# A change to a kernel

A Trainium2 kernel in raw Bass. Each change is traced through the code before it is run; then its result is given, and at the end why.

## The inputs

The reference program's inputs, by name, type and shape:

~~~text
x: float32 [8, 2048, 64]
adj: int32 [2048, 2048]
L0_gnn_W: float32 [64, 64]
L0_gnn_a: float32 [128, 2048]
L1_gnn_Wh: float32 [4, 64, 64]
L1_gnn_bh: float32 [4, 64]
L1_gnn_Wo: float32 [64, 256]
L1_gnn_bo: float32 [64]
L1_gnn_gamma: float32 [64]
L1_gnn_beta: float32 [64]
L2_gnn_weight: float32 [64, 64]
L2_gnn_a: float32 [128, 1]
L3_gnn_W: float32 [64, 64]
L3_gnn_a: float32 [128]
~~~

## The kernel

This version passes the check below. Parts that the changes do not touch are left out, as marked.

~~~python
import concourse.bass as bass
from concourse import mybir
from contextlib import ExitStack
F32 = mybir.dt.float32
F32R = mybir.dt.float32r
BF16 = mybir.dt.bfloat16
I32 = mybir.dt.int32
ALU = mybir.AluOpType
ACT = mybir.ActivationFunctionType
X_AXIS = mybir.AxisListType.X
B, N, D = 8, 2048, 64
P = 128
NB = N // P
H = 4
BANK = 512
NC = N // BANK
HALF = N // 2
MASKED = -1.0e30
EMPTY = -1.0e29
EPS = 1e-5
SIDE_AT = 2
UNITS = 7
GAT2, ADD1, ADD2 = H, H + 1, H + 2
SLOPES = {ADD1: 0.01, ADD2: 0.2}
CH = NB // NC
RING = 3
PROJ = {GAT2: 0, 0: 1, 1: 0, 2: 1, 3: 0}
class Row:
    def __init__(self, unit, t, hn, k):
        self.unit, self.t, self.hn, self.k = unit, t, hn, k
        self.gat = unit <= GAT2
class Segment:
    def __init__(self, units, gap, carried, ahead, tasks):
# ... lines 34 to 37 left out
        if ahead:
            units = units + [(GAT2, 2)]
        for n, (unit, hn) in enumerate(units):
            if n and (gap == "all" or (gap == "last" and n == len(units) - 1)):
                self.rows += [None] * 3
            self.starts.append(len(self.rows))
            for t in range(NB if k < self.blocks else 2):
                row = Row(unit, t, hn, k)
                row.slot = 1 if k == self.blocks - 1 and k % RING == 0 else (k % self.blocks) % RING
                row.nth = n_gat if row.gat else n_add
                row.copier, row.count = [], []
                for q in range(NC):
                    by_dve = not row.gat and q % 2 == 1
                    row.copier.append("dve" if by_dve else "act")
                    row.count.append(dve_tiles if by_dve else act_tiles)
                    dve_tiles, act_tiles = dve_tiles + by_dve, act_tiles + (not by_dve)
                self.rows.append(row)
                n_gat, n_add, k = n_gat + row.gat, n_add + (not row.gat), k + 1
        blocks = [r for r in self.rows if r]
        for row in blocks:
            before = [r.k for r in blocks[:row.k] if r.slot == row.slot]
            row.slot_user = before[-1] if before else row.k - RING
            row.before = blocks[row.k - 1] if row.k else None
        own = [r for r in blocks if r.k < self.blocks]
        self.gats = sum(r.gat for r in own)
        self.adds = len(own) - self.gats
        self.act_tiles = sum(r.copier.count("act") for r in own)
        self.dve_tiles = sum(r.copier.count("dve") for r in own)
        self.steps = range(self.first, len(self.rows) + (0 if ahead else 2))
        for step, name, unit, c in tasks:
            self.tasks.setdefault(step, []).append((name, unit, c))
        assert all(k in ("before", "after") or k in self.steps for k in self.tasks), self.tasks.keys()
    def row(self, step):
        return self.rows[step] if 0 <= step < len(self.rows) else None
    def tally(self, *names):
        return sum(name in names for tasks in self.tasks.values() for name, _, _ in tasks)
def prologue():
    tasks = [("before", name, 0, c) for name in ("xn",) for c in range(NC)]
    tasks += [("before", name, 0, c) for c in range(NC) for name in ("proj", "hn")]
    for u in range(H - 1):
        for c in range(NC):
            tasks += [(NB * u + 2 + 3 * c, "proj", u + 1, c), (NB * u + 3 + 3 * c, "hn", u + 1, c)]
    tasks += [(NB * H + 2, name, GAT2, c) for c in range(NC) for name in ("z0", "z1", "proj", "hn")]
    return Segment([(0, 1), (1, 2), (2, 1), (3, 2)], "last", False, True, tasks)
def main_loop():
    tasks = []
    a1, h1, h2, h3, a2 = (NB * n for n in range(2, 7))
    for c in range(NC):
        n = CH * c
        tasks += [(2 + 3 * c, "xn", 0, c), (3 + 3 * c, "proj", 0, c), (4 + 3 * c, "hn", 0, c)]
        tasks += [(6 + n, "lna", GAT2, c), (9 + n, "lnb", GAT2, c), (11 + n, "lnc", GAT2, c)]
        tasks += [(14 + n, "xt", ADD1, c), (15 + n, "h", ADD1, c), (16 + n, "r", ADD1, c)]
        p1, n1 = ((17, 21), (25, 29), (30, 31), (a1 + 1, a1 + 3))[c]
        tasks += [(p1, "proj", 1, c), (n1, "hn", 1, c)]
        tasks += [(h1 + 2 + 2 * c, "ra", ADD1, c), (h1 + 5 + 2 * c, "rb", ADD1, c)]
        tasks += [(h1 + 2 * c, "proj", 2, c), (h1 + 1 + 2 * c, "hn", 2, c)]
        tasks += [(h1 + 8 + 3 * c, "xt", ADD2, c), (h1 + 9 + 3 * c, "h", ADD2, c), (h1 + 10 + 3 * c, "r", ADD2, c)]
        tasks += [(h2 + 4 + 2 * c, "proj", 3, c), (h2 + 5 + 2 * c, "hn", 3, c)]
        z = (h3 + 7, h3 + 11, a2 + 5, a2 + 9)[c]
        tasks += [(z, "z0", GAT2, c), (z + 1, "z1", GAT2, c)]
        m = (a2 + 1, a2 + 3, a2 + 7, a2 + 11)[c]
        tasks += [(m, "proj", GAT2, c), (m + 1, "hn", GAT2, c)]
        tasks += [(h3 + 4 + n, "close", h3 + n + 3, c), (a2 + 3 + n, "open", a2 + n + 3, c)]
        ra, rb = (a2 + 6 + n, a2 + 8 + n) if c < NC - 1 else ("after", "after")
        tasks += [(ra, "ra", ADD2, c), (rb, "rb", ADD2, c)]
    return Segment([(GAT2, 2), (0, 1), (ADD1, 0), (1, 2), (2, 1), (3, 2), (ADD2, 0)], None, True, True, tasks)
def epilogue():
    tasks = []
    a1, a2 = NB + 3, 2 * (NB + 3)
    for c in range(NC):
        n = CH * c
        tasks += [(min(n + 6 + m, a1 - 1), name, GAT2, c) for m, name in enumerate(("lna", "lnb", "lnc"))]
        tasks += [(min(n + 9 + m, a1 - 1), name, ADD1, c) for m, name in enumerate(("xt", "h", "r"))]
        tasks += [(min(a1 + n + 6 + m, a2 - 1), name, ADD1, c) for m, name in enumerate(("ra", "rb"))]
        tasks += [(min(a1 + n + 8 + m, a2 - 1), name, ADD2, c) for m, name in enumerate(("xt", "h"))]
        tasks += [(a2 - 1, "r", ADD2, c), (a1 + n + 3, "close", NB + n + 3, c)]
        ra, rb = (a2 + 6 + n, a2 + 7 + n) if c < NC - 1 else ("after", "after")
        tasks += [(ra, "ra", ADD2, c), (rb, "rb", ADD2, c)]
    return Segment([(GAT2, 2), (ADD1, 0), (ADD2, 1)], "all", True, False, tasks)
PROLOGUE, LOOP, EPILOGUE = prologue(), main_loop(), epilogue()
class Count:
    def __init__(self, sem, each):
        self.sem, self.each, self.n, self.batch = sem, each, 0, None
    def value(self, n=None):
        n = self.n if n is None else n
        return n if self.batch is None else self.batch * self.each + n
def enter_loop(counts, b):
    for c in counts:
        c.batch, c.start = b, c.n
def leave_loop(counts):
    for c in counts:
        assert c.n - c.start == c.each, (c.sem, c.n - c.start, c.each)
        c.batch, c.n = None, c.start + (B - 1) * c.each
def run_segments(eng, counts, run):
    run(PROLOGUE)
    with eng.Fori(0, B - 1) as b:
        enter_loop(counts, b)
        run(LOOP)
        leave_loop(counts)
    run(EPILOGUE)
def drain_link(eng):
    eng.drain()
def stand_alone_wait(eng, sem, value, gates):
    eng.wait_ge(sem, value)
    eng.sem_inc(gates, 1)
def norm_start(nc, dve, x, sq, sums, var, groups, var_ready):
    drain_link(dve)
    nc.vector.tensor_reduce(sums, x, axis=X_AXIS, op=ALU.add)
    drain_link(dve)
    nc.vector.scalar_tensor_tensor(out=x, in0=spread(sums, groups), scalar=-1.0 / D, in1=x,
                                   op0=ALU.mult, op1=ALU.add)
    drain_link(dve)
    nc.vector.tensor_tensor(sq, x, x, ALU.mult)
    drain_link(dve)
    nc.vector.tensor_reduce(var, sq, axis=X_AXIS, op=ALU.add)
    drain_link(dve)
    nc.vector.tensor_scalar(var, var, 1.0 / D, EPS, ALU.mult, ALU.add).then_inc(var_ready, 1)
def spread(v, groups):
    return v.unsqueeze(2).to_broadcast([P, groups, D])
def gated_sum_layer(nc, x, xt, adj, w, at, x1, mask, ident, half_power, diag, out_sem):
    BD = B * D
    PAIRS = B // 2
    JOUTER = 4
    ACCS = 5
    ctx = ExitStack()
    with ctx:
        def sb(name, shape, dt):
            return ctx.enter_context(nc.sbuf_tensor(name, shape, dt))
        def ps(name):
            return ctx.enter_context(nc.psum_tensor(name, [P, BANK], F32))
        def sem(name):
            return ctx.enter_context(nc.semaphore(name))
        xtp = sb("xtp", [P, PAIRS, N + 1], F32)
        w2 = sb("w2", [P, P], F32)
        hn = sb("hn", [P, NB, BD], F32)
        parts = sb("parts", [P, 3, NB, BD], BF16)
        rest = sb("rest", [P, 2, BD], F32)
# ... lines 175 to 211 left out
        def _(sp):
            sp.wait_ge(cleared, 2)
            sp.dma_start(w2[0:D, 0:D], w).then_inc(w_in, 16)
            sp.dma_start(w2[D:P, D:P], w).then_inc(w_in, 16)
            for pair in range(PAIRS):
                sp.dma_start(xtp[:, pair, 2:], xt[pair, :, 1:]).then_inc(xt_in, 16)
            for k in range(NB):
                for half in range(2):
                    if k >= 1:
                        sp.wait_ge(adj_used, 2 * k + half - 1)
                    sp.dma_start(adjb[:, half, :], adj[k * P:(k + 1) * P, half * HALF:(half + 1) * HALF])\
                      .then_inc(adj_in[half], 16)
        @block.gpsimd
        def _(pool):
# ... lines 226 to 233 left out
            for k in range(NB):
                pool.wait_ge(var_ready, k + 1)
                nc.gpsimd.tensor_tensor(st[:, 2, :], st[:, 1, :], half_power[:, 0:B],
                                        ALU.pow).then_inc(pow_done, 1)
        @block.tensor
        def _(pe):
            pe.wait_ge(w_in, 32)
            pe.wait_ge(xt_in, 16 * PAIRS)
            pe.wait_ge(id_ready, 4)
            for k in range(NB):
                if k >= 1:
                    pe.wait_ge(hn_copied, k)
                for pair in range(PAIRS):
                    last = nc.tensor.matmul(ph[:, pair * P:(pair + 1) * P],
                                            xtp[:, pair, 1 + k * P:1 + (k + 1) * P], w2[:],
                                            start=True, stop=True)
# ... lines 250 to 252 left out
                for pair in range(PAIRS):
                    last = nc.tensor.matmul(pshift[:, pair * P:(pair + 1) * P],
                                            xtp[:, pair, k * P:(k + 1) * P], w2[:],
                                            start=True, stop=True)
                last.then_inc(hs_ready, 1)
                pe.wait_ge(hn_copied, k + 1)
                last = nc.tensor.matmul(psum[:], ones[:], hn[:, k, :], start=(k == 0), stop=(k == NB - 1))
            last.then_inc(sum_ready, 1)
            for j in range(NB):
                pe.wait_ge(adj_used, 2 * j + 2)
                pe.wait_ge(parts_ready, j + 1)
                for i in range(JOUTER):
                    for part in range(3):
                        last = nc.tensor.matmul(acc[i][:], mask[:, j, i * P:(i + 1) * P],
                                                parts[:, part, j, :], start=(j == 0 and part == 0),
                                                stop=(j == NB - 1 and part == 2))
                    if j == NB - 1:
                        last.then_inc(acc_ready, 1)
            for i in range(JOUTER, NB):
                if i >= ACCS:
                    pe.wait_ge(acc_read, i - ACCS + 1)
                for j in range(NB):
                    for part in range(3):
                        last = nc.tensor.matmul(acc[i % ACCS][:], mask[:, j, i * P:(i + 1) * P],
                                                parts[:, part, j, :], start=(j == 0 and part == 0),
                                                stop=(j == NB - 1 and part == 2))
                last.then_inc(acc_ready, 1)
        @block.scalar
        def _(act):
# ... lines 282 to 284 left out
            for k in range(NB):
                act.wait_ge(h_ready, k + 1)
                nc.scalar.copy(hn[:, k, :], ph[:]).then_inc(hn_copied, 1)
                act.wait_ge(hs_ready, k + 1)
                nc.scalar.copy(parts[:, 0, k, :], pshift[:]).then_inc(part1, 1)
# ... lines 290 to 304 left out
        def _(dve):
            for k in range(NB):
                for half in range(2):
                    dve.wait_ge(adj_in[half], 16 * (k + 1))
                    nc.vector.tensor_scalar(mask[:, k, half * HALF:(half + 1) * HALF], adjb[:, half, :], 0,
                                            None, ALU.is_gt).then_inc(adj_used, 1)
                dve.wait_ge(part1, k + 1)
                r = rest[:, k % 2, :]
# ... lines 313 to 319 left out
            for i in range(NB):
# ... lines 321 to 330 left out
                nc.vector.tensor_tensor(t2[:].rearrange("p (b d) -> p b d", b=B),
                                        acc[i % ACCS][:].rearrange("p (b d) -> p b d", b=B), a2,
                                        ALU.mult).then_inc(acc_read, 1)
                drain_link(dve)
                nc.vector.tensor_tensor(t, t, t2[:], ALU.add)
# ... lines 336 to 349 left out
                dve.wait_ge(pow_done, i + 1)
                nc.vector.tensor_tensor(t3, t3, spread(st[:, 2, :], B), ALU.mult).then_inc(x1_ready, 1)
            for k in range(NB):
                nc.vector.tensor_scalar(mask[:, k, :], mask[:, k, :], -1.0, -MASKED, ALU.add, ALU.mult)
# ... lines 354 to 358 left out
def diagonal_blocks(mask):
    return bass.AP(mask[:].tensor, 0, [[NB * N, P], [N + P, NB], [1, P]])
def attention_layers(nc, x1, out, whd, bh, wod, bo, gamma, beta, w2, a2, w3, a3,
                     mask, ident, half_power, diag):
    ctx = ExitStack()
    with ctx:
        def sb(name, shape, dt):
            return ctx.enter_context(nc.sbuf_tensor(name, shape, dt))
        def sem(name):
            return ctx.enter_context(nc.semaphore(name))
# ... lines 369 to 379 left out
        hn = [sb(f"hn{i}", [P, NB, D], F32) for i in range(3)]
        rows = sb("rows", [P, RING, N], F32)
        sr = sb("sr", [P, N], F32)
        pt = sb("pt", [P, 2, N], F32)
        nm = sb("nm", [P, NB, 2], F32)
        rs = sb("rs", [P, NB], F32)
        rc = sb("rc", [P, NB], F32)
# ... lines 387 to 400 left out
        pss = ctx.enter_context(nc.psum_tensor("pss", [P, N], F32))
        tp = [ctx.enter_context(nc.psum_tensor(f"tp{i}", [P, BANK], F32)) for i in range(2)]
        po = ctx.enter_context(nc.psum_tensor("po", [P, BANK], F32))
        px = ctx.enter_context(nc.psum_tensor("px", [P, BANK], F32))
# ... lines 405 to 436 left out
        pv_ready = sem("pv_ready")
        out_read = sem("out_read")
# ... lines 439 to 441 left out
        CONSTS = 10
        ROWS = LOOP.blocks
        TASKS = LOOP.tally
        @block.sync
        def _(sp):
# ... lines 447 to 463 left out
            with sp.Fori(0, B - 1) as b:
                stand_alone_wait(sp, xn_psum, b * NC + 2 * NC, gates)
                sp.dma_start(xin[:], x1[bass.ds(b + 2, 1)].rearrange("o (k p) d -> p (o k) d", p=P))\
                  .then_inc(xin_in, 16)
                dst = out[bass.ds(b, 1)].rearrange("o (k p) d -> p (o k) d", p=P)
                for c in range(NC):
                    blocks = slice(c * CH, (c + 1) * CH)
                    stand_alone_wait(sp, x_done, b * NC + c + 1, gates)
                    sp.dma_start(dst[:, blocks, :], xb[:, blocks, :]).then_inc(x_out, 16)
                stand_alone_wait(sp, x_out, b * (16 * NC) + 16 * NC, gates)
                sp.dma_start(xb[:], x1[bass.ds(b + 1, 1)].rearrange("o (k p) d -> p (o k) d", p=P))\
                  .then_inc(xb_in, 16)
            dst = out[B - 1].rearrange("(k p) d -> p k d", p=P)
            for c in range(NC):
                blocks = slice(c * CH, (c + 1) * CH)
                sp.wait_ge(x_done, (B - 1) * NC + c + 1)
                sp.dma_start(dst[:, blocks, :], xb[:, blocks, :]).then_inc(x_out, 16)
            sp.wait_ge(x_out, B * 16 * NC)
            sp.wait_ge(xin_in, 16 * (B + 1))
        @block.gpsimd
        def _(pool):
# ... lines 485 to 490 left out
            counts = (norms, sr_c, tr_c, read_c, mr_c, diag_c)
            def wait(count, n=None):
                stand_alone_wait(pool, count.sem, count.value(n), gates)
            def run_task(segment, name, unit, c):
                blocks = slice(c * CH, (c + 1) * CH)
                if name in ("lna", "lnb", "ra"):
                    norms.n += 1
                    wait(norms)
                    nc.gpsimd.tensor_tensor(st[:, 2, blocks], st[:, 1, blocks], half_power[:, 0:CH], ALU.pow)\
                      .then_inc(pow_done, 1)
                elif name == "r":
                    sr_c.n += 1
                elif name in ("close", "open"):
                    last = [r for r in segment.rows if r and r.k == unit][0]
                    if last.gat:
                        wait(read_c, read_c.n + 2 * last.k + 2)
                    else:
                        wait(mr_c, mr_c.n + last.nth + 1)
                    view = diagonal_blocks(mask)[:, blocks, :]
                    nc.gpsimd.tensor_tensor(view, view, diag[:, blocks, :],
                                            ALU.add if name == "close" else ALU.subtract).then_inc(diag_set, 1)
                    diag_c.n += 1
            def mask_row(row):
                if row.t == 0:
                    wait(sr_c)
                if row.unit == ADD2 and row.t % CH == 0:
                    wait(diag_c)
                wait(tr_c, tr_c.n + NC * (row.slot_user + 1))
                nc.gpsimd.tensor_tensor(rows[:, row.slot, :], sr[:], mask[:, row.t, :], ALU.add)\
                  .then_inc(mr_ready, 1)
            def run_segment(segment):
                for task in segment.tasks.get("before", ()):
                    run_task(segment, *task)
                for s in segment.steps:
                    row = segment.row(s + 1)
                    if row and not row.gat and row.t > 0:
                        mask_row(row)
                    for task in segment.tasks.get(s, ()):
                        run_task(segment, *task)
                    if row and not row.gat and row.t == 0:
                        mask_row(row)
                for task in segment.tasks.get("after", ()):
# ... lines 533 to 538 left out
            run_segments(pool, counts, run_segment)
        @block.tensor
        def _(pe):
            xin_c = Count(xin_in, 16)
# ... lines 543 to 547 left out
            h2_c = Count(h2_ready, TASKS("proj"))
            hn_c = Count(hn_ready, TASKS("hn", "h"))
            lr_c = Count(lr_ready, TASKS("h"))
            sr_c = Count(sr_ready, TASKS("r"))
            read_c = Count(scores_read, ROWS * 2)
            exp_c = Count(exp_ready, ROWS)
            copied = {"act": Count(pt_act, LOOP.act_tiles), "dve": Count(pt_dve, LOOP.dve_tiles)}
            out_c = Count(out_read, ROWS)
            counts = (xin_c, xr_c, xn_c, xt_c, z_c, zt_c, h2_c, hn_c, lr_c, sr_c, read_c, exp_c, copied["act"],
                      copied["dve"], out_c)
            px_reader = [None]
            def wait(count, n=None):
                stand_alone_wait(pe, count.sem, count.value(n), gates)
            def wait_copy(row, q):
                count = copied[row.copier[q]]
                wait(count, count.n + row.count[q] + 1)
            def px_free():
                if px_reader[0] is not None:
                    wait(px_reader[0])
            def px_used(count):
                count.n += 1
                px_reader[0] = count
            def run_task(name, unit, c):
                cols = slice(c * BANK, (c + 1) * BANK)
                if name == "xn":
# ... lines 573 to 576 left out
                    for q in range(CH):
                        last = nc.tensor.transpose(px[0:D, q * P:(q + 1) * P], xin[:, c * CH + q, :], ident[:])
                    last.then_inc(xn_psum, 1)
                    px_used(xn_c)
                elif name == "xt":
# ... lines 582 to 584 left out
                    for q in range(CH):
                        last = nc.tensor.transpose(px[0:D, q * P:(q + 1) * P], xb[:, c * CH + q, :], ident[:])
                    last.then_inc(xt_psum, 1)
                    px_used(xt_c)
                elif name in ("z0", "z1"):
# ... lines 590 to 594 left out
                    for q in range(CH):
                        last = nc.tensor.transpose(px[:, q * P:(q + 1) * P],
                                                   z[:, c * CH + q, k * P:(k + 1) * P], ident[:])
                    last.then_inc(zt_psum, 1)
                    px_used(zt_c)
                elif name == "proj":
                    px_free()
                    if unit == GAT2:
                        wait(zt_c)
                        for k in range(2):
                            last = nc.tensor.matmul(px[:], wo[:, k, :], zt[:, c % 2, k, :],
                                                    start=(k == 0), stop=(k == 1))
                    else:
                        wait(xn_c)
                        last = nc.tensor.matmul(px[:], wh[:, unit, :], xt[:, cols], start=True, stop=True)
                    last.then_inc(proj_psum, 1)
                    px_used(h2_c)
                elif name == "hn":
                    px_free()
                    for q in range(CH):
                        last = nc.tensor.transpose(px[:, q * D:(q + 1) * D], hf[:, q * P:(q + 1) * P],
                                                   ident[D:P, D:P])
                    last.then_inc(hn_psum, 1)
                    px_used(hn_c)
                elif name == "h":
                    px_free()
                    wait(xt_c)
                    for q in range(CH):
                        last = nc.tensor.matmul(px[:, q * (D + 2):(q + 1) * (D + 2)], xc[:, q * P:(q + 1) * P],
                                                wl[:, unit - ADD1, :], start=True, stop=True)
                    last.then_inc(hn_psum, 1)
                    px_used(lr_c)
                    hn_c.n += 1
                elif name == "r":
                    px_free()
                    wait(lr_c)
                    for q in range(CH):
                        k = c * CH + q
                        last = nc.tensor.transpose(px[:, q * P:(q + 1) * P],
                                                   rt[:, k:k + 1].to_broadcast([P, P]), ident[:])
                    last.then_inc(right_psum, 1)
                    px_used(sr_c)
            def dot_products(row):
                i, rows_t = PROJ[row.unit], slice(row.t * P, (row.t + 1) * P)
                if row.t == 0:
                    wait(h2_c)
                for half in range(2):
                    if row.k:
                        wait(read_c, read_c.n + 2 * (row.k - 1) + half + 1)
                    for c in range(half * NC // 2, (half + 1) * NC // 2):
                        cols = slice(c * BANK, (c + 1) * BANK)
                        moving = ha[i][:, cols]
                        nc.tensor.matmul(pss[:, cols], ha[i][:, rows_t], moving, start=True, stop=False)
                        last = nc.tensor.matmul(pss[:, cols], hb[i][:, rows_t], moving, start=False, stop=True)
                    last.then_inc(scores_ready, 1)
            def run_segment(segment):
                for task in segment.tasks.get("before", ()):
                    run_task(*task)
                for s in segment.steps:
                    row, turned, summed = (segment.row(s - n) for n in range(3))
                    if row and row.gat:
                        dot_products(row)
                    if row and row.t == 0:
                        wait(hn_c)
                    for q in range(NC):
                        if q == (0 if row and not row.gat else SIDE_AT):
                            for task in segment.tasks.get(s, ()):
                                run_task(*task)
                        if turned:
                            if q == 0:
                                wait(exp_c, exp_c.n + turned.k + 1)
                            if q >= 2:
                                wait_copy(turned, q - 2)
                            elif turned.k:
                                wait_copy(turned.before, q + 2)
                            for r in range(CH):
                                jb = CH * q + r
                                last = nc.tensor.transpose(tp[q % 2][:, r * P:(r + 1) * P],
                                                           rows[:, turned.slot, jb * P:(jb + 1) * P], ident[:])
                            last.then_inc(tr_ready, 1)
                        if summed:
                            if q == 0:
                                wait_copy(summed, NC - 2)
                                wait_copy(summed, NC - 1)
                                if summed.k or out_c.n:
                                    wait(out_c, out_c.n + summed.k)
                            for jb in range(CH * q, CH * (q + 1)):
                                last = nc.tensor.matmul(po[:, 0:D], pt[:, summed.k % 2, jb * P:(jb + 1) * P],
                                                        hn[summed.hn][:, jb, :], start=(jb == 0),
                                                        stop=(jb == NB - 1))
                            if q == NC - 1:
                                last.then_inc(pv_ready, 1)
                for task in segment.tasks.get("after", ()):
                    run_task(*task)
                exp_c.n += segment.blocks
                out_c.n += segment.blocks
                read_c.n += 2 * segment.blocks
                copied["act"].n += segment.act_tiles
                copied["dve"].n += segment.dve_tiles
            pe.wait_ge(const_in, 16 * CONSTS)
            pe.wait_ge(slopes_set, 1)
            run_segments(pe, counts, run_segment)
        @block.scalar
        def _(act):
            xn_c = Count(xn_psum, TASKS("xn"))
            xt_c = Count(xt_psum, TASKS("xt"))
            zt_c = Count(zt_psum, TASKS("z0", "z1"))
            proj_c = Count(proj_psum, TASKS("proj"))
            hn_c = Count(hn_psum, TASKS("hn", "h"))
            right_c = Count(right_psum, TASKS("r"))
            sr_c = Count(sr_ready, TASKS("r"))
            lr_c = Count(lr_ready, TASKS("h"))
            read_c = Count(scores_read, ROWS * 2)
            tr_c = Count(tr_ready, ROWS * NC)
            pv_c = Count(pv_ready, ROWS)
            counts = (xn_c, xt_c, zt_c, proj_c, hn_c, right_c, sr_c, lr_c, read_c, tr_c, pv_c)
            def wait(count, n=None):
                stand_alone_wait(act, count.sem, count.value(n), gates)
            def next_of(count):
                count.n += 1
                wait(count)
            def run_task(name, unit, c):
                cols = slice(c * BANK, (c + 1) * BANK)
                blocks = slice(c * CH, (c + 1) * CH)
                if name == "xn":
                    next_of(xn_c)
                    nc.scalar.copy(xt[:, cols], px[0:D, :]).then_inc(xn_ready, 1)
                elif name == "xt":
                    next_of(xt_c)
                    nc.scalar.copy(xc[:], px[0:D, :]).then_inc(xt_ready, 1)
                elif name in ("z0", "z1"):
                    next_of(zt_c)
                    nc.scalar.copy(zt[:, c % 2, int(name[1]), :], px[:]).then_inc(zt_ready, 1)
                elif name == "proj":
                    i = PROJ[unit]
                    next_of(proj_c)
                    nc.scalar.copy(ha[i][0:D, cols], px[0:D, :])
                    nc.scalar.copy(hb[i][D:P, cols], px[D:P, :])
                    nc.scalar.copy(hf, px[D:P, :]).then_inc(h1_ready, 1)
                elif name == "hn":
                    next_of(hn_c)
                    nc.scalar.copy(hn[hn_of(unit)][:, blocks, :],
                                   px[:, 0:CH * D].rearrange("p (k d) -> p k d", d=D)).then_inc(hn_ready, 1)
                elif name == "h":
                    next_of(hn_c)
                    lr_c.n += 1
                    nc.scalar.copy(hn[hn_of(unit)][:, blocks, :],
                                   px[:, 0:CH * (D + 2)].rearrange("p (k d) -> p k d", d=D + 2)[:, :, 0:D])\
                      .then_inc(hn_ready, 1)
                elif name == "r":
                    next_of(right_c)
                    sr_c.n += 1
                    nc.scalar.mul(sr[:, cols], px[:], SLOPES[unit]).then_inc(sr_ready, 1)
            where = [None]
            def hn_of(unit):
                return [r.hn for r in where[0].rows if r and r.unit == unit][0]
            def copy_tile(row, q):
                if not row or row.copier[q] != "act":
                    return
                if q == 0 and (row.k >= 2 or pv_c.n):
                    wait(pv_c, pv_c.n + row.k - 1)
                wait(tr_c, tr_c.n + NC * row.k + q + 1)
                nc.scalar.copy(pt[:, row.k % 2, q * BANK:(q + 1) * BANK], tp[q % 2][:]).then_inc(pt_act, 1)
            def lift_row(row):
                slope = SLOPES[row.unit]
                if row.t == 0:
                    wait(lr_c)
                    wait(sr_c)
                for half in range(2):
                    cols = slice(half * HALF, (half + 1) * HALF)
                    wait(read_c, read_c.n + 2 * (row.k - 1) + half + 1)
                    nc.scalar.activation(pss[:, cols], sr[:, cols], ACT.Relu, scale=(1.0 - slope) / slope,
                                         bias=ls[:, row.unit - ADD1, row.t:row.t + 1]).then_inc(lift_ready, 1)
            def run_segment(segment):
                where[0] = segment
                for task in segment.tasks.get("before", ()):
                    run_task(*task)
                for s in segment.steps:
                    row, turned, following = segment.row(s), segment.row(s - 1), segment.row(s + 1)
                    additive = any(r and not r.gat for r in (row, following))
                    copy_tile(turned, 0)
                    copy_tile(turned, 1)
                    if additive:
                        for task in segment.tasks.get(s, ()):
                            run_task(*task)
                    if following and not following.gat:
                        lift_row(following)
                    if row:
                        wait(read_c, read_c.n + 2 * row.k + 2)
                        nc.scalar.activation(rows[:, row.slot, :], rows[:, row.slot, :], ACT.Exp, scale=-1.0,
                                             bias=nm[:, row.t, 1:2], accum_out=rs[:, row.t:row.t + 1])\
                          .then_inc(exp_ready, 1)
                    if not additive:
                        for task in segment.tasks.get(s, ()):
                            run_task(*task)
                    copy_tile(turned, 2)
                    copy_tile(turned, 3)
                for task in segment.tasks.get("after", ()):
                    run_task(*task)
                read_c.n += 2 * segment.blocks
                tr_c.n += NC * segment.blocks
                pv_c.n += segment.blocks
            run_segments(act, counts, run_segment)
        @block.vector
        def _(dve):
            h1_c = Count(h1_ready, TASKS("proj"))
            hn_c = Count(hn_ready, TASKS("hn", "h"))
            xb_c = Count(xb_in, 16)
            pow_c = Count(pow_done, TASKS("lna", "lnb", "ra"))
            diag_c = Count(diag_set, TASKS("open", "close"))
            scores_c = Count(scores_ready, LOOP.gats * 2)
            lift_c = Count(lift_ready, LOOP.adds * 2)
            mr_c = Count(mr_ready, LOOP.adds)
            tr_c = Count(tr_ready, ROWS * NC)
            pv_c = Count(pv_ready, ROWS)
            counts = (h1_c, hn_c, xb_c, pow_c, diag_c, scores_c, lift_c, mr_c, tr_c, pv_c)
            def wait(count, n=None):
                stand_alone_wait(dve, count.sem, count.value(n), gates)
            def next_of(count):
                count.n += 1
                wait(count)
            def each(v):
                return v[:].unsqueeze(1).to_broadcast([P, CH, D])
            def run_task(name, unit, c):
                cols = slice(c * BANK, (c + 1) * BANK)
                blocks = slice(c * CH, (c + 1) * CH)
                yc, xbc, sq = y[:, blocks, :], xb[:, blocks, :], tmp[:]
                sums, var, rstd = (st[:, n, blocks] for n in range(3))
                if name == "proj":
                    i = PROJ[unit]
                    next_of(h1_c)
                    nc.vector.tensor_tensor(ha[i][D:P, cols], px[D:P, :], hb[i][D:P, cols].bitcast(F32),
                                            ALU.subtract)
                    nc.vector.tensor_tensor(hb[i][0:D, cols], px[0:D, :], ha[i][0:D, cols].bitcast(F32),
                                            ALU.subtract).then_inc(h2_ready, 1)
                elif name == "hn":
                    hn_c.n += 1
                elif name == "h":
                    next_of(hn_c)
                    pair = px[:, 0:CH * (D + 2)].rearrange("p (k d) -> p k d", d=D + 2)
                    nc.vector.tensor_scalar(ls[:, unit - ADD1, blocks].unsqueeze(2), pair[:, :, D:D + 1],
                                            1.0 - SLOPES[unit], None, ALU.mult)
                    nc.vector.tensor_copy(rt[:, blocks].unsqueeze(2), pair[:, :, D + 1:D + 2])\
                      .then_inc(lr_ready, 1)
                elif name == "lna":
                    drain_link(dve)
                    nc.vector.scalar_tensor_tensor(out=yc, in0=yc, scalar=0.2, in1=yc, op0=ALU.mult,
                                                   op1=ALU.max)
                    norm_start(nc, dve, yc, sq, sums, var, CH, var_ready)
                elif name == "lnb":
                    next_of(pow_c)
                    nc.vector.tensor_tensor(yc, yc, spread(rstd, CH), ALU.mult)
                    drain_link(dve)
                    nc.vector.tensor_tensor(yc, yc, each(gam), ALU.mult)
                    drain_link(dve)
                    nc.vector.tensor_tensor(yc, yc, each(bet), ALU.add)
                    if c == 0:
                        xb_c.n += 16
                        wait(xb_c)
                    drain_link(dve)
                    nc.vector.tensor_tensor(xbc, xbc, yc, ALU.add)
                    norm_start(nc, dve, xbc, sq, sums, var, CH, var_ready)
                elif name in ("lnc", "rb"):
                    next_of(pow_c)
                    drain_link(dve)
                    nc.vector.tensor_tensor(xbc, xbc, spread(rstd, CH), ALU.mult)\
                      .then_inc(x_done if unit == ADD2 else x_ready, 1)
                elif name == "ra":
                    drain_link(dve)
                    nc.vector.tensor_tensor(xbc, xbc, yc, ALU.add)
                    norm_start(nc, dve, xbc, sq, sums, var, CH, var_ready)
            def masked_scores(row):
                if row.gat:
                    if row.slot_user >= 0 or tr_c.n:
                        wait(tr_c, tr_c.n + NC * (row.slot_user + 1))
                else:
                    wait(mr_c, mr_c.n + row.nth + 1)
                for half in range(2):
                    cols = slice(half * HALF, (half + 1) * HALF)
                    scores = rows[:, row.slot, cols]
                    count = scores_c if row.gat else lift_c
                    wait(count, count.n + 2 * row.nth + half + 1)
                    nc.vector.tensor_tensor_reduce(
                        out=scores, in0=pss[:, cols], in1=mask[:, row.t, cols] if row.gat else scores,
                        scale=-1.0, scalar=(-2 * MASKED if half == 0 else nm[:, row.t, 0:1]),
                        op0=ALU.add, op1=ALU.min, accum_out=nm[:, row.t, half:half + 1]).then_inc(scores_read, 1)
                    if half == 0:
                        drain_link(dve)
            def copy_tile(row, q):
                if not row or row.copier[q] != "dve":
                    return
                if q == 1:
                    wait(pv_c, pv_c.n + row.k - 1)
                wait(tr_c, tr_c.n + NC * row.k + q + 1)
                nc.vector.tensor_copy(pt[:, row.k % 2, q * BANK:(q + 1) * BANK], tp[q % 2][:]).then_inc(pt_dve, 1)
            def divide(row):
                t, unit = row.t, row.unit
                wait(pv_c, pv_c.n + row.k + 1)
                nc.vector.reciprocal(rc[:, t:t + 1], rs[:, t:t + 1])
                drain_link(dve)
                if row.gat:
                    dst, bias = (z[:, t, unit * D:(unit + 1) * D], bhs[:, unit, :]) if unit < H else \
                                (y[:, t, :], bos[:])
                    nc.vector.scalar_tensor_tensor(out=dst, in0=po[:, 0:D], scalar=rc[:, t:t + 1], in1=bias,
                                                   op0=ALU.mult, op1=ALU.add).then_inc(out_read, 1)
                else:
                    nc.vector.tensor_scalar(y[:, t, :], po[:, 0:D], rc[:, t:t + 1], None, ALU.mult)\
                      .then_inc(out_read, 1)
                if unit < H and t % CH == CH - 1:
                    part = z[:, t + 1 - CH:t + 1, unit * D:(unit + 1) * D]
                    drain_link(dve)
                    nc.vector.scalar_tensor_tensor(out=part, in0=part, scalar=0.2, in1=part, op0=ALU.mult,
                                                   op1=ALU.max).then_inc(z_ready, 1)
            def run_segment(segment):
                for task in segment.tasks.get("before", ()):
                    run_task(*task)
                for s in segment.steps:
                    row, turned, summed = (segment.row(s - n) for n in range(3))
                    if row:
                        if row.unit == GAT2 and row.t == 0 and segment is LOOP:
                            wait(diag_c, diag_c.n + TASKS("close") + 1)
                        if row.unit == GAT2 and row.t == CH:
                            wait(diag_c, diag_c.n)
                        masked_scores(row)
                    copy_tile(turned, 1)
                    for task in segment.tasks.get(s, ()):
                        run_task(*task)
                    copy_tile(turned, 3)
                    if summed:
                        divide(summed)
                for task in segment.tasks.get("after", ()):
                    run_task(*task)
                tr_c.n += NC * segment.blocks
                pv_c.n += segment.blocks
                scores_c.n += 2 * segment.gats
                lift_c.n += 2 * segment.adds
                mr_c.n += segment.adds
                diag_c.n += segment.tally("open", "close")
                drain_link(dve)
            dve.wait_ge(const_in, 16 * CONSTS)
            for k in range(2):
                for side in range(2):
                    drain_link(dve)
                    nc.vector.tensor_tensor(wa, wl[:, k:k + 1, 0:D], av[:, 2 * k + side:2 * k + side + 1, :],
                                            ALU.mult)
                    drain_link(dve)
                    last = nc.vector.tensor_reduce(wl[:, k, D + side:D + side + 1], wa, axis=X_AXIS, op=ALU.add)
            last.then_inc(slopes_set, 1)
            diag_c.n += TASKS("open", "close")
            run_segments(dve, counts, run_segment)
def build(nc, x, xt, adj, w0, a0, whd, bh, wod, bo, gamma, beta, w2, a2, w3, a3, out):
    x1 = nc.dram_tensor("x1", [B + 1, N, D], F32).ap()
    with ExitStack() as ctx:
        mask = ctx.enter_context(nc.sbuf_tensor("mask", [P, NB, N], BF16))
        diag = ctx.enter_context(nc.sbuf_tensor("diag", [P, NB, P], BF16))
        ident = ctx.enter_context(nc.sbuf_tensor("ident", [P, P], F32))
        half_power = ctx.enter_context(nc.sbuf_tensor("half_power", [P, NB], F32))
        gated_sum_layer(nc, x, xt, adj, w0, a0, x1, mask, ident, half_power, diag, None)
        attention_layers(nc, x1, out, whd, bh, wod, bo, gamma, beta, w2, a2, w3, a3,
                         mask, ident, half_power, diag)
def kernel(x, adj, L0_gnn_W, L0_gnn_a, L1_gnn_Wh, L1_gnn_bh, L1_gnn_Wo, L1_gnn_bo, L1_gnn_gamma,
# ... lines 956 to 959 left out
    def c(v):
        return np.ascontiguousarray(v)
# ... lines 962 to 982 left out
    args = [nc.dram_tensor(f"in_{n}", a.shape, mybir.dt.from_np(a.dtype), kind="ExternalInput").ap()
            for n, a in arrays.items()]
    out = nc.dram_tensor("out_0", [B, N, D], F32, kind="ExternalOutput").ap()
# ... lines 986 to 989 left out
~~~

## The check

Each version is built for the chip and then run in the instruction-level simulator with its race detector on. The run must end, and the outputs must be finite and agree with the reference within bounds. A version can fail by a data race, a semaphore race, a deadlock, NaN or inf, wrong values, a read of memory that it has not written, or a refusal by the build. The simulator fills memory that was never written with NaN and refuses most reads of bytes that still belong to an earlier tile. The race detector takes semaphore waits and drains, with what follows from them, as order. Queue order serves between TensorE's matmuls and transposes, except in the row-tile case below; on another engine it does not order a compute instruction's write after an earlier compute instruction's read, whatever the distance. It also counts as data races, when nothing orders them, two engines on one PSUM bank and 32-partition quadrant, reads included; two matmuls from different row tiles of one tiling mode into one bank and quadrant; and two Pool instructions in which different Q7 cores both read or both write the same 16 partitions, the cores being counted from each operand's start partition. A wait on an engine's compute instruction covers its earlier compute instructions. Most reads of SBUF or PSUM bytes last written under another tensor's name are refused, padding included.

## Change 1, to the kernel above

~~~diff
--- before.py
+++ after.py
@@ -87,7 +87,7 @@
         tasks += [(2 + 3 * c, "xn", 0, c), (3 + 3 * c, "proj", 0, c), (4 + 3 * c, "hn", 0, c)]
         tasks += [(6 + n, "lna", GAT2, c), (9 + n, "lnb", GAT2, c), (11 + n, "lnc", GAT2, c)]
         tasks += [(14 + n, "xt", ADD1, c), (15 + n, "h", ADD1, c), (16 + n, "r", ADD1, c)]
-        p1, n1 = ((17, 21), (25, 29), (30, 31), (a1 + 1, a1 + 3))[c]
+        p1, n1 = ((17, 21), (25, 29), (a1 + 1, a1 + 3), (a1 + 5, a1 + 7))[c]
         tasks += [(p1, "proj", 1, c), (n1, "hn", 1, c)]
         tasks += [(h1 + 2 + 2 * c, "ra", ADD1, c), (h1 + 5 + 2 * c, "rb", ADD1, c)]
         tasks += [(h1 + 2 * c, "proj", 2, c), (h1 + 1 + 2 * c, "hn", 2, c)]
@@ -660,6 +660,16 @@
                         if q == (0 if row and not row.gat else SIDE_AT):
                             for task in segment.tasks.get(s, ()):
                                 run_task(*task)
+                        if summed:
+                            wait_copy(summed, q)
+                            if q == 0 and (summed.k or out_c.n):
+                                wait(out_c, out_c.n + summed.k)
+                            for jb in range(CH * q, CH * (q + 1)):
+                                last = nc.tensor.matmul(po[:, 0:D], pt[:, summed.k % 2, jb * P:(jb + 1) * P],
+                                                        hn[summed.hn][:, jb, :], start=(jb == 0),
+                                                        stop=(jb == NB - 1))
+                            if q == NC - 1:
+                                last.then_inc(pv_ready, 1)
                         if turned:
                             if q == 0:
                                 wait(exp_c, exp_c.n + turned.k + 1)
@@ -672,18 +682,6 @@
                                 last = nc.tensor.transpose(tp[q % 2][:, r * P:(r + 1) * P],
                                                            rows[:, turned.slot, jb * P:(jb + 1) * P], ident[:])
                             last.then_inc(tr_ready, 1)
-                        if summed:
-                            if q == 0:
-                                wait_copy(summed, NC - 2)
-                                wait_copy(summed, NC - 1)
-                                if summed.k or out_c.n:
-                                    wait(out_c, out_c.n + summed.k)
-                            for jb in range(CH * q, CH * (q + 1)):
-                                last = nc.tensor.matmul(po[:, 0:D], pt[:, summed.k % 2, jb * P:(jb + 1) * P],
-                                                        hn[summed.hn][:, jb, :], start=(jb == 0),
-                                                        stop=(jb == NB - 1))
-                            if q == NC - 1:
-                                last.then_inc(pv_ready, 1)
                 for task in segment.tasks.get("after", ()):
                     run_task(*task)
                 exp_c.n += segment.blocks
@@ -771,14 +769,14 @@
                     run_task(*task)
                 for s in segment.steps:
                     row, turned, following = segment.row(s), segment.row(s - 1), segment.row(s + 1)
-                    additive = any(r and not r.gat for r in (row, following))
+                    additive = row and not row.gat
                     copy_tile(turned, 0)
                     copy_tile(turned, 1)
                     if additive:
                         for task in segment.tasks.get(s, ()):
                             run_task(*task)
-                    if following and not following.gat:
-                        lift_row(following)
+                        if following and not following.gat:
+                            lift_row(following)
                     if row:
                         wait(read_c, read_c.n + 2 * row.k + 2)
                         nc.scalar.activation(rows[:, row.slot, :], rows[:, row.slot, :], ACT.Exp, scale=-1.0,
@@ -789,6 +787,8 @@
                             run_task(*task)
                     copy_tile(turned, 2)
                     copy_tile(turned, 3)
+                    if not additive and following and not following.gat:
+                        lift_row(following)
                 for task in segment.tasks.get("after", ()):
                     run_task(*task)
                 read_c.n += 2 * segment.blocks
@@ -919,9 +919,9 @@
                     copy_tile(turned, 1)
                     for task in segment.tasks.get(s, ()):
                         run_task(*task)
-                    copy_tile(turned, 3)
                     if summed:
                         divide(summed)
+                    copy_tile(turned, 3)
                 for task in segment.tasks.get("after", ()):
                     run_task(*task)
                 tr_c.n += NC * segment.blocks
~~~

### Trace

1. The diff, hunk by hunk.
- Hunk 1, `main_loop`: "proj"/"hn" of unit 1 move for c = 2 from steps (30, 31) to (33, 35) and for c = 3 from (33, 35) to (37, 39), with `a1` = 32. Touches `px`, `ha[1]`, `hb[1]`, `hf`, `hn[2]`.
- Hunks 2 and 3, TensorE: the `summed` matmuls into `po` move ahead of the `turned` transposes in each q; `wait_copy(summed, q)` per q replaces the two waits at q = 0. Touches `pt`, `po`, `tp`, `pv_ready`, `out_read`.
- Hunks 4 and 5, ScalarE: `additive` now depends on `row` alone; for a gat or empty row, `lift_row(following)` moves behind `copy_tile(turned, 3)`. Touches `pss`, `lift_ready`, `exp_ready`.
- Hunk 6, VectorE: `divide(summed)` moves ahead of `copy_tile(turned, 3)`. Touches `po`, `tp[1]`, `pt_dve`.
No shape, allocation or operand is new. Parts of `Segment.__init__` and of the `run_task` and `run_segment` bodies are left out and are not relied on.

2. LOOP layout, 16 rows per unit: GAT2 0-15, unit 0 16-31, ADD1 32-47, unit 1 48-63, unit 2 64-79, unit 3 80-95, ADD2 96-111, two GAT2 rows ahead. Task counts are unchanged, so the `Count` totals in `leave_loop` hold.

3. Hunk 1: are `ha[1]`, `hb[1]`, `hn[2]` free and ready? `ha[1]` is last read by `dot_products` of unit 0 at step 31; the copies now follow a TensorE matmul of step 33 or 37 through `proj_psum`. First use is step 48, under `wait(h2_c)` and `wait(hn_c)` at `row.t == 0`. `hn[2]` was last read by GAT2's sums at step 17. The pairs run 25/29, 33/35, 37/39, so `hf` is read by one "hn" before the next "proj" writes it, and `px_free()` after "proj" waits on `h2_ready`, which follows `h1_ready`. In steps 33-39 TensorE runs tasks at q = 0, ScalarE before its lift, as the old 33/35 did. The hunk is sound.

4. Hunk 2, data order on `pt`. Each q reads `pt[:, summed.k % 2, q*512:(q+1)*512]` after `wait_copy(summed, q)`, the exact writer. The copy of row k into half k % 2 waits for `pv_c.n + row.k - 1`, the sum of row k - 2: on ScalarE at q = 0, on VectorE at q = 1. Unchanged. `po`: the first matmul waits for `out_c.n + summed.k`, the divide of the row before. With the divide's own wait on `pv_ready`, bank `po` is therefore never held by both engines.

5. Does the new TensorE order cycle with ScalarE in a gat step s? TensorE at q = 0 now waits for `out_read` of row s-3 and the copies of row s-2 before any transpose. Both come from step s-1 of VectorE and ScalarE. `pv_ready` of row s-2 comes at q = 3, after the q = 2 transposes, which need ScalarE's copy 0 of row s-1. That copy waits for `pv_ready` of row s-3, from step s-1. ScalarE's copies 2 and 3 come after Exp(s), which needs `masked_scores(s)`, first on VectorE. No cycle for s = 5 or s = 20.

6. Hunk 6 in an additive step, s = 40 (turned 39, summed 38). VectorE: `masked_scores(40)`, copy 1 of row 39, tasks, `divide(38)` waiting for `pv_ready` 39 (relative), copy 3. TensorE: sum q = 3 of row 38 itself waits only for copy 3 of row 38, from step 39, and comes after the q = 2 transposes, which need ScalarE's copy 0 of row 39; the sum increments `pv_ready` and TensorE then waits `wait_copy(turned, 1)`, already issued by VectorE ahead of the divide. The q = 3 sum does not wait for copy 3 of row 39, so the divide does not depend on copy 3. `rs[:, t]` is covered because the sum follows the transposes of row 38, which waited for `exp_ready`. The order resolves.

7. Hunk 5, step 31 of LOOP (row 31 gat, following 32 is ADD1, t = 0). The "r" tasks sit at 16, 20, 24, 28; step 31 has no unit-1 task any more. ScalarE: copies 0, 1 of row 30, Exp(31), copies 2, 3, `lift_row(32)` with `wait(lr_c)`, `wait(sr_c)`, and `read_c.n + 63`, `+ 64`, which order the write of `pss` after VectorE's reads for row 31. VectorE step 32 waits for `lift_ready`, given at the end of ScalarE's step 31; TensorE's step 31 needs nothing from row 32. Row 48 overwrites `pss` after `read_c` of row 47, which follows its lift. Step 95 has the same form; its "close" task (`h3 + 4 + 12` = 96) lies in step 96 on Pool, and `mask_row(97)` ahead of it has t = 1, while row 96 waits on three closes at steps 84, 88, 92. Unchanged and unaffected by the lift.

8. EPILOGUE, gap "all": rows 0-15 GAT2, steps 16-18 empty, ADD1 at 19 = `a1`. At step 18 `row` is None and `following` is ADD1 t = 0. Before, `additive` was true: tasks, then lift. Now `additive` is None: the `if not additive` tasks run, the copies return on `not row` (turned is step 17, empty), then `lift_row`. Tasks clamped to `a1 - 1` = 18 include "xt", "h", "r" of the late chunks; they still precede `wait(lr_c)` and `wait(sr_c)`, so the counts include all four chunks. Step 37 (`a2 - 1`) holds all four "r" of ADD2 and behaves alike. Each additive row is lifted once: by hunk 4 when the row before is additive, by hunk 5 otherwise.

9. EPILOGUE tasks against the divides. "lna" for c = 3 sits at min(18, 18) = 18, after `divide` of row 15 at step 17. "ra" of ADD1 c at `a1 + n + 6` follows the divide of t = n + 3 at `a1 + n + 5`. Tasks still precede the divide within a step, so hunk 6 changes nothing here.

10. A task that writes `hn` against the moved sums. A TensorE task runs before the sum of the same q, as before; the sum's position relative to tasks is the same. `hn[0]` (ADD1, read until step 49) is rewritten by "h" of ADD2 from step 57. `hn[1]` for unit 2 is written from step 49, unit 0's last sum being at 33. GAT2's "hn" into `hn[2]` starts at step 98, one step after unit 3's last sum at 97; the copy waits on a later TensorE instruction. All ordered.

11. Neighbours on VectorE. `divide` ends with a write to `y` or `z`; copy 3 touches `pt` and `tp[1]` only. Copy 3 of row k writes `pt` half k % 2 after copy 1's `pv` wait on the same sequencer. `tp[1]` is rewritten at q = 1 of the next step after `wait_copy(turned.before, 3)`. For the first turned row of a segment (`turned.k` = 0 in the prologue) nothing precedes; in carried segments rows 0 and 1 were started ahead and `turned.k` ≥ 1. `z_ready` fires slightly earlier with the same count.

12. Segment start. At LOOP step 2, summed is row 0, whose copies were made in the ahead step of the previous segment; counts `count.n + row.count[q] + 1` are 1-4 past the segment total, which those ScalarE copies supplied. The old waits used the same formula for q = 2, 3.

13. No certain fault was found. The riskiest new access is the write of `pss` by the moved `lift_row`, closed by `wait(read_c, read_c.n + 2 * (row.k - 1) + half + 1)`; the riskiest new wait is `divide`'s on `pv_c` ahead of copy 3, met because the q = 3 sum does not wait for copy 3 of the turned row. The version is expected to pass; a deadlock at a unit boundary is the residual risk.

Verdict before the run: it passes the check (chance of passing: 80 in 100).

### Result

The version passed the check.

## Why change 1 passed

A near version failed with a data race:

~~~text
PsumBankConflict: PSUM bank conflict (core 0): DVE READ(po) and the earlier PE WRITE(po) both use PSUM bank 6, partitions 0-31, and nothing orders them: the earlier instruction is PE instruction #1037 and engine DVE is only synchronized with PE instructions through #1021.
Prior Instruction I-2777 :  PE Matmult out=[dt.float32@po_set+64:[[512, 128], [1, 64]]] in=[dt.float32@hn1_set+192:[[1024, 128], [1, 64]], dt.float32@pt_set+2432:[[4096, 128], [1, 128]]] start_tensor_calc=False stop_tensor_calc=False tile_size=(128, 128) tile_position=(0, 0) 
[cut]
~~~

From that version to this one (the hunks that bear on the fault; 2 others are left out):

~~~diff
--- before.py
+++ after.py
@@ -661,4 +661,14 @@
                             for task in segment.tasks.get(s, ()):
                                 run_task(*task)
+                        if summed:
+                            wait_copy(summed, q)
+                            if q == 0 and (summed.k or out_c.n):
+                                wait(out_c, out_c.n + summed.k)
+                            for jb in range(CH * q, CH * (q + 1)):
+                                last = nc.tensor.matmul(po[:, 0:D], pt[:, summed.k % 2, jb * P:(jb + 1) * P],
+                                                        hn[summed.hn][:, jb, :], start=(jb == 0),
+                                                        stop=(jb == NB - 1))
+                            if q == NC - 1:
+                                last.then_inc(pv_ready, 1)
                         if turned:
                             if q == 0:
@@ -673,17 +683,4 @@
                                                            rows[:, turned.slot, jb * P:(jb + 1) * P], ident[:])
                             last.then_inc(tr_ready, 1)
-                        if summed:
-                            sums = po[:, summed.k % 2 * D:(summed.k % 2 + 1) * D]
-                            if q == 0:
-                                wait_copy(summed, NC - 2)
-                                wait_copy(summed, NC - 1)
-                                if summed.k >= 2 or out_c.n:
-                                    wait(out_c, out_c.n + summed.k - 1)
-                            for jb in range(CH * q, CH * (q + 1)):
-                                last = nc.tensor.matmul(sums, pt[:, summed.k % 2, jb * P:(jb + 1) * P],
-                                                        hn[summed.hn][:, jb, :], start=(jb == 0),
-                                                        stop=(jb == NB - 1))
-                            if q == NC - 1:
-                                last.then_inc(pv_ready, 1)
                 for task in segment.tasks.get("after", ()):
                     run_task(*task)
@@ -893,5 +890,4 @@
             def divide(row):
                 t, unit = row.t, row.unit
-                sums = po[:, row.k % 2 * D:(row.k % 2 + 1) * D]
                 wait(pv_c, pv_c.n + row.k + 1)
                 nc.vector.reciprocal(rc[:, t:t + 1], rs[:, t:t + 1])
@@ -900,8 +896,8 @@
                     dst, bias = (z[:, t, unit * D:(unit + 1) * D], bhs[:, unit, :]) if unit < H else \
                                 (y[:, t, :], bos[:])
-                    nc.vector.scalar_tensor_tensor(out=dst, in0=sums, scalar=rc[:, t:t + 1], in1=bias,
+                    nc.vector.scalar_tensor_tensor(out=dst, in0=po[:, 0:D], scalar=rc[:, t:t + 1], in1=bias,
                                                    op0=ALU.mult, op1=ALU.add).then_inc(out_read, 1)
                 else:
-                    nc.vector.tensor_scalar(y[:, t, :], sums, rc[:, t:t + 1], None, ALU.mult)\
+                    nc.vector.tensor_scalar(y[:, t, :], po[:, 0:D], rc[:, t:t + 1], None, ALU.mult)\
                       .then_inc(out_read, 1)
                 if unit < H and t % CH == CH - 1:
~~~

The place most exposed is `po`, a single `[P, BANK]` PSUM tile that TensorE writes with the sums and VectorE reads in `divide`. The rule comes from the check and from the Trainium skill, "PSUM — Partial Sum Buffer": two engines on one bank and quadrant collide even on disjoint columns, so the guard goes by bank, not by address.

This version keeps the engines in strict turn. At q = 0 `wait(out_c, out_c.n + summed.k)` holds row k's first matmul until the divide of row k - 1 has incremented `out_read`. `wait(pv_c, pv_c.n + row.k + 1)` holds the divide until row k's last matmul completes. The passing kernel had both lines; the change carries the first to its new place unaltered.

The near version split `po` by columns, `sums = po[:, summed.k % 2 * D:...]`, and waited only for `out_c.n + summed.k - 1`, the divide of row k - 2. Row k's matmuls could then run while row k - 1 was being divided. The message fits: the write goes to `po_set+64`, an odd row's columns, reads `hn1_set`, and is TensorE #1037, while VectorE is synchronized through #1021 only. The reader is likely the divide of the even row before. Message and skill page agree; a chip run was not run.

The trace in hindsight. Step 4 decided it: "the first matmul waits for `out_c.n + summed.k`", the wait the near version loosened. Steps 5 and 6 closed the cycles; the pass settles step 13's deadlock doubt for the simulator.

Steps 1 and 3 name the wrong arrays. `PROJ` maps unit 1 to 0, so the moved "proj" tasks write `ha[0]` and `hb[0]`, not `ha[1]` and `hb[1]`. Those were last read by `dot_products` of GAT2 at step 15, not of unit 0 at step 31; "proj" of unit 1 starts at step 17, so step 3's conclusion stands. Step 5 is loose: at q = 0 TensorE waits for copies 0 and 2 of row s-2 before the first transpose, and for copies 1 and 3 at q = 1. The step numbers in steps 7 and 10 hold when recounted.

In LOOP `a1` is `NB * 2` = 32 and `h1` is `NB * 3` = 48; in the EPILOGUE of steps 8 and 9 `a1` is `NB + 3` = 19. Step 12 rested on left-out `__init__` lines.

To carry over. When a change moves or loosens the waits around a matmul accumulator that another engine evacuates, check that the first matmul waits for the read of the immediately preceding result in that bank. Alternating columns inside one PSUM bank gives no double buffering.
